# A change to a kernel

A Trainium2 kernel in Tile for eight cores. Each change is traced through the code before it is run; then its result is given, and at the end why.

## The inputs

From the reference program:

~~~python
kernel_name = 'mk_cond_resid_d4_seqx_r2_5446cb'
~~~

The reference program's inputs, by name, type and shape, before any split over the cores:

~~~text
x: bfloat16 [32, 128, 2048]
cond_128: bfloat16 [32, 128]
fside_S_0: bfloat16 [128]
L0_cond_weight: bfloat16 [128, 32, 9]
L0_cond_c_weight: bfloat16 [128, 128]
L1_cond_W0: bfloat16 [128, 128]
L1_cond_b0: bfloat16 [128]
L1_cond_W1: bfloat16 [128, 128]
L1_cond_b1: bfloat16 [128]
L1_cond_W2: bfloat16 [128, 8]
L1_cond_b2: bfloat16 [8]
L1_cond_weight: bfloat16 [8, 128, 128, 1]
L1_cond_bias_k: bfloat16 [8, 128]
L2_cond_W0: bfloat16 [128, 128]
L2_cond_b0: bfloat16 [128]
L2_cond_W1: bfloat16 [128, 128]
L2_cond_b1: bfloat16 [128]
L2_cond_W2: bfloat16 [128, 8]
L2_cond_b2: bfloat16 [8]
L2_cond_weight: bfloat16 [8, 128, 128, 1]
L2_cond_bias_k: bfloat16 [8, 128]
L3_cond_weight: bfloat16 [128, 32, 9]
L3_cond_c_weight: bfloat16 [128, 128]
~~~

## The kernel

This version passes the check below.

~~~python
from concourse import mybir
from concourse.libnrt import PhysicalAddress, logical_to_physical_core_id
import concourse.replica_groups as rg
BF = mybir.dt.bfloat16
F32 = mybir.dt.float32
ACT = mybir.ActivationFunctionType
ALU = mybir.AluOpType
AX = mybir.AxisListType
XA = 104
Z_CUTS = [0, 102, 307, 512]
PIECES = [(0, Z_CUTS[k], Z_CUTS[k + 1]) for k in range(3)] + [(b, lo, hi) for b in (1, 2, 3) for lo, hi in ((0, 255), (255, 512))]
GROUPS = ((0,), (1,), (2, 3), (4, 5, 6, 7))
PARTS = ((1,) * 9, (1,) * 9, (2, 2, 2, 2, 2, 2, 2, 2, 1), (2, 3, 3, 3, 3, 3, 3, 2, 1))
JOBS = []
for parts in PARTS:
    js = []
    for i, (b, lo, hi) in enumerate(PIECES):
        cuts = [lo + (hi - lo) * k // parts[i] for k in range(parts[i] + 1)]
        js += [(i, b, c0, c1) for c0, c1 in zip(cuts, cuts[1:])]
    JOBS.append(js)
def store_order():
    ready = [0.0, 2.9, 7.6, 12.6, 17.4, 23.0, 28.9, 32.8, 35.9]
    links = ((0.0, 0.0), (1.0, 0.002), (1.0, 0.0124), (1.5, 0.021))
    order = []
    for gi, (lag, rate) in enumerate(links):
        free = 0.0
        for j, (i, b, m0, m1) in enumerate(JOBS[gi]):
            free = max(free, ready[i]) + rate * (m1 - m0)
            order.append((free + lag, i, gi, j))
    return [(gi, j) for t, i, gi, j in sorted(order)]
ENG = mybir.EngineType
def input_shard_spec():
    b = ("core_a", "core_b", "hbm")
    return {"x": (b, None, None), "cond_128": (b, None)}
def kernel(tc, ins, outs):
    nc = tc.nc
    out = outs[0]
    NB = 4
    with (
        tc.sbuf_pool(name="const", bufs=1) as cp,
        tc.sbuf_pool(name="work", bufs=2) as wp,
        tc.psum_pool(name="psm", bufs=8) as psm,
        nc.allow_non_contiguous_dma(reason="small transposed loads"),
    ):
      with tc.manual_schedule(engines={ENG.PE, ENG.DVE, ENG.Activation, ENG.Pool, ENG.SP}):
        V_, A_ = "V", "A"
        cT = cp.tile([128, NB], BF, name="cT")
        W0 = [cp.tile([128, 128], BF, name=f"W0_{l}") for l in (0, 1)]
        W1 = [cp.tile([128, 128], BF, name=f"W1_{l}") for l in (0, 1)]
        KW = [cp.tile([128, 8, 128], BF, name=f"KW_{l}") for l in (0, 1)]
        br0 = [cp.tile([1, 128], BF, name=f"br0_{l}") for l in (0, 1)]
        br1 = [cp.tile([1, 128], BF, name=f"br1_{l}") for l in (0, 1)]
        bk = [cp.tile([128, 128], BF, name=f"bk_{l}") for l in (0, 1)]
        W2 = cp.tile([128, 2, 8], BF, name="W2")
        br2x = cp.tile([1, 2, 128], BF, name="br2x")
        W2x = cp.tile([128, 2, 128], BF, name="W2x")
        h2p = cp.tile([128, 24], BF, name="h2p")
        onep = cp.tile([1, 24], BF, name="onep")
        craw = [cp.tile([128, 288], BF, name=f"craw{i}") for i in range(2)]
        cw = [cp.tile([128, 128], BF, name=f"cw{i}") for i in range(2)]
        frow = cp.tile([1, 128], BF, name="frow")
        xs = [cp.tile([128, 2048], BF, name=f"x{b}") for b in range(NB)]
        ident = cp.tile([128, 128], BF, name="ident")
        ones = cp.tile([1, 128], BF, name="ones")
        onesm = cp.tile([128, 128], BF, name="onesm")
        warm = cp.tile([128, 512], BF, name="warm")
        dummy = cp.tile([128, 8], F32, name="dummy")
        wpad = [cp.tile([128, 16, 32], BF, name=f"wpad{i}") for i in range(2)]
        E = cp.tile([128, 2, 4, 16], BF, name="E")
        xp = [cp.tile([128, 4, 514], BF, name=f"xp{i}") for i in range(2)]
        x3 = [cp.tile([128, 4, 514], BF, name=f"x3{i}") for i in range(2)]
        yt = [cp.tile([128, 4, 512], BF, name=f"y{i}") for i in range(2)]
        eyes = cp.tile([128, 32], BF, name="eyes")
        R = cp.tile([128, 16], BF, name="R")
        irep = cp.tile([128, 4, 128], BF, name="irep")
        TT = [cp.tile([128, 12, 128], BF, name=f"TT{i}") for i in range(2)]
        VB = cp.tile([128, 8], F32, name="VB")
        Z = [cp.tile([128, 2048], BF, name=f"z{b}") for b in range(NB)]
        L = lambda l, n: ins[f"L{l + 1}_cond_{n}"]
        def load(eng, t, s):
            eng.dma_start(out=t, in_=s)
        nc.vector.memset(ident[:], 0.0)
        nc.vector.memset(warm[:], 0.0)
        nc.vector.memset(dummy[:], 0.0)
        nc.scalar.activation(out=dummy[:, 0:4], in_=dummy[:, 4:8], func=ACT.Gelu)
        for t, n in ((br0, "b0"), (br1, "b1")):
            for l in (0, 1):
                load(nc.gpsimd, t[l][:], L(l, n)[:].unsqueeze(0))
        load(nc.gpsimd, craw[0][:], ins["L0_cond_weight"][:, :, :].rearrange("o i t -> o (i t)"))
        load_br2 = lambda eng, l: load(eng, br2x[:, l, :].rearrange("o (k r) -> o k r", k=8),
                                       L(l, "b2")[:].unsqueeze(0).unsqueeze(2).to_broadcast([1, 8, 16]))
        load_br2(nc.gpsimd, 0)
        pair = lambda t: t[:].rearrange("p (l x) -> p l x", x=12)[:, :, 0:4]
        nc.vector.memset(h2p[:], 0.0)
        nc.vector.memset(onep[:], 0.0)
        nc.vector.memset(pair(onep), 1.0)
        nc.vector.memset(ones[:], 1.0)
        nc.vector.memset(onesm[:], 1.0)
        for i in (0, 1):
            nc.vector.memset(wpad[i][:], 0.0)
            nc.vector.memset(bk[i][:], 0.0)
        nc.gpsimd.affine_select(out=ident[:], in_=ident[:], compare_op=ALU.not_equal, fill=1.0, base=0,
                                pattern=[[-1, 128]], channel_multiplier=1)
        for l in (0, 1):
            load(nc.gpsimd, bk[l][0:128:16, :], L(l, "bias_k")[:, :])
        load(nc.sync, cT[:], ins["cond_128"][:, :].rearrange("b d -> d b"))
        for l in (0, 1):
            load(nc.sync, W0[l][:], L(l, "W0")[:, :])
        for l in (0, 1):
            load(nc.sync, W1[l][:], L(l, "W1")[:, :])
        for l in (0, 1):
            load(nc.sync, W2[:, l, :], L(l, "W2")[:, :])
        load_br2(nc.sync, 1)
        kw = lambda l: load(nc.sync, KW[l][:], L(l, "weight")[:, :, :, :].rearrange("k (r j) i one -> (k r) j (i one)", j=8))
        load(nc.sync, xs[0][:, 0:4 * XA], ins["x"][0, :, 0:4 * XA])
        kw(0)
        kw(1)
        load(nc.sync, cw[0][:], ins["L0_cond_c_weight"][:, :])
        load(nc.sync, cw[1][:], ins["L3_cond_c_weight"][:, :])
        load(nc.sync, craw[1][:], ins["L3_cond_weight"][:, :, :].rearrange("o i t -> o (i t)"))
        load(nc.sync, frow[:], ins["fside_S_0"][:].unsqueeze(0))
        load(nc.sync, xs[0][:, 4 * XA:2048], ins["x"][0, :, 4 * XA:2048])
        for b in (1, 2, 3):
            load(nc.sync, xs[b][:], ins["x"][b])
        for t in xp + x3:
            nc.vector.memset(t[:, :, 0:514:513], 0.0)
        with nc.allow_low_precision("exact 0/1 sum"):
            nc.vector.reduce_sum(out=eyes[:], in_=ident[:].rearrange("p (g i) -> p i g", g=4), axis=AX.X)
            nc.vector.reduce_sum(out=R[:], in_=ident[:].rearrange("p (k r) -> p r k", k=8), axis=AX.X)
        held = []
        def evac(e, o, i, bias=None):
            if e == V_:
                if bias is None:
                    nc.vector.tensor_copy(out=o, in_=i)
                else:
                    nc.vector.tensor_scalar(out=o, in0=i, scalar1=bias, scalar2=None, op0=ALU.add)
            elif bias is None:
                nc.scalar.copy(out=o, in_=i)
            else:
                nc.scalar.activation(out=o, in_=i, func=ACT.Identity, bias=bias)
        def fill_a(i):
            nc.vector.tensor_copy(out=wpad[i][:, 3:12, :], in_=craw[i][:].rearrange("o (i t) -> o t i", t=9))
        def fill_b(i):
            nc.vector.tensor_tensor(out=wpad[i][:, 7, :], in0=wpad[i][:, 7, :], in1=eyes[:], op=ALU.add)
        def toeplitz(i, q, e, hold=False):
            ps = psm.tile([128, 512], F32, name="ps_m")
            for k in range(3):
                si = 3 - q + 4 * k
                nc.tensor.matmul(ps[:, 128 * k:128 * k + 128], lhsT=wpad[i][:, si:si + 4, :], rhs=ident[:],
                                 start=True, stop=True)
            args = (e, TT[i][:, 3 - q:12 - q:4, :], ps[:, 0:384].rearrange("p (a b) -> p a b", a=3))
            held.append(args) if hold else evac(*args)
        cwT = cp.tile([128, 2, 128], BF, name="cwT")
        def context_turn(e):
            ps = psm.tile([128, 512], F32, name="ps_m")
            for i in (0, 1):
                nc.tensor.matmul(ps[:, 128 * i:128 * i + 128], lhsT=cw[i][:], rhs=ident[:], start=True, stop=True)
            evac(e, cwT[:].rearrange("d i o -> d (i o)"), ps[:, 0:256])
        def context_acc():
            ps = psm.tile([128, 512], F32, name="ps_m")
            for i in (0, 1):
                nc.tensor.matmul(ps[:, 4 * i:4 * i + 4], lhsT=cwT[:, i, :], rhs=cT[:], start=True, stop=False)
                nc.tensor.matmul(ps[:, 4 * i:4 * i + 4], lhsT=frow[:], rhs=ones[:, 0:4], start=False, stop=True)
            nc.vector.tensor_copy(out=VB[:], in_=ps[:, 0:8])
        def groups(n, sizes=None):
            if sizes is None:
                sizes = (4,) if n <= 128 else (2, 2) if n <= 256 else (1, 1, 1, 1)
            return [list(range(sum(sizes[:i]), sum(sizes[:i + 1]))) for i in range(len(sizes))]
        def conv(b, i, src, dst, m0, m1, engs, gs=range(4), sizes=None):
            n = m1 - m0
            for gi, ql in enumerate(groups(n, (2, 1, 1) if 128 < n <= 256 else sizes)):
                if gi not in gs:
                    continue
                ps = psm.tile([128, 512], F32, name="ps_m")
                for s, q in enumerate(ql):
                    for j in (-1, 0, 1):
                        for g in range(4):
                            sl = slice(32 * g, 32 * g + 32)
                            nc.tensor.matmul(ps[sl, s * n:s * n + n], lhsT=TT[i][:, 4 * j - q + 7, sl],
                                             rhs=src[:, g, 1 + m0 + j:1 + m1 + j], start=(j == -1), stop=(j == 1))
                evac(engs[gi % len(engs)], dst[:, ql[0]:ql[-1] + 1, m0:m1],
                     ps[:, 0:len(ql) * n].rearrange("p (q m) -> p q m", m=n), bias=VB[:, 4 * i + b:4 * i + b + 1])
        def stage_0(b, m0, m1, engs, **kw):
            conv(b, 0, xp[b % 2], yt[b % 2], m0, m1, engs, **kw)
        def stage_3(b, m0, m1, engs, **kw):
            conv(b, 1, x3[b % 2], Z[b][:].rearrange("c (m q) -> c q m", q=4), m0, m1, engs, **kw)
        def quads(w, src, a0, a1, gs=range(4), sizes=None):
            n = a1 - a0
            for gi, gl in enumerate(groups(n, sizes)):
                if gi not in gs:
                    continue
                ps = psm.tile([128, 512], F32, name="ps_m")
                for s, g in enumerate(gl):
                    for p in range(4):
                        nc.tensor.matmul(ps[32 * p:32 * p + 32, s * n:s * n + n], lhsT=w[:, 32 * g:32 * g + 32],
                                         rhs=src[:, p, a0:a1], start=True, stop=True)
                yield gl, ps
        def stage_T(b, a0, a1, engs, gs=range(4), hold=False):
            n = a1 - a0
            for gi, (gl, ps) in enumerate(quads(ident, xs[b][:].rearrange("c (m p) -> c p m", p=4), a0, a1, gs)):
                args = (engs[gi % len(engs)], xp[b % 2][:, gl[0]:gl[-1] + 1, 1 + a0:1 + a1],
                        ps[:, 0:len(gl) * n].rearrange("p (g m) -> p g m", m=n))
                if hold:
                    held.append(args)
                else:
                    evac(*args)
        def stage_M(b, a0, a1, engs, mid=None):
            n = a1 - a0
            for gi, (gl, ps) in enumerate(quads(MT[:, b, :], yt[b % 2], a0, a1, sizes=(1, 1, 1, 1) if n > 128 else None)):
                if mid is not None:
                    mid()()
                e = engs[gi % len(engs)]
                if e == V_ and len(gl) > 1:
                    nc.vector.tensor_tensor(
                        out=x3[b % 2][:, gl[0]:gl[-1] + 1, 1 + a0:1 + a1],
                        in0=ps[:, 0:len(gl) * n].rearrange("p (g m) -> p g m", m=n),
                        in1=U[:, b, gl[0]:gl[-1] + 1].unsqueeze(2).to_broadcast([128, len(gl), n]), op=ALU.add)
                else:
                    for s, g in enumerate(gl):
                        evac(e, x3[b % 2][:, g, 1 + a0:1 + a1], ps[:, s * n:s * n + n], bias=U[:, b, g:g + 1])
        N1T = cp.tile([128, 4, 128], BF, name="N1T")
        A2T = cp.tile([128, 4, 128], BF, name="A2T")
        N1 = cp.tile([128, 4, 128], BF, name="N1")
        MT = cp.tile([128, 4, 128], BF, name="MT")
        UN = cp.tile([128, 4], BF, name="UN")
        U = cp.tile([128, 4, 4], F32, name="U")
        PA = [None, None]
        def maps_mix(l):
            PA[l] = psm.tile([128, 512], F32, name="ps_m")
            for j in range(8):
                nc.tensor.matmul(PA[l][:, 64 * j:64 * j + 64], lhsT=KW[l][:, j, :],
                                 rhs=E[:, l].rearrange("p b r -> p (b r)"), start=True, stop=True)
        def mix(l, b):
            return PA[l][:].rearrange("i (j b r) -> i b r j", j=8, b=4)[:, b]
        split = lambda t: t.rearrange("i (r j) -> i r j", j=8)
        def maps_norm_a(b):
            nc.vector.scalar_tensor_tensor(out=split(N1T[:, b, :]), in0=mix(0, b), scalar=rs[:, b:b + 1],
                                           in1=split(ident[:]), op0=ALU.mult, op1=ALU.add)
        def maps_norm_b(b):
            nc.scalar.activation(out=split(A2T[:, b, :]), in_=mix(1, b), func=ACT.Copy, scale=rs[:, 4 + b:5 + b])
        def maps_turn(b0, b1, e):
            pt = psm.tile([128, 512], F32, name="ps_m")
            n = 128 * (b1 - b0)
            for b in range(b0, b1):
                nc.tensor.matmul(pt[:, 128 * (b - b0):128 * (b - b0) + 128], lhsT=N1T[:, b, :], rhs=ident[:],
                                 start=True, stop=True)
            evac(e, N1[:, b0:b1, :].rearrange("p b i -> p (b i)"), pt[:, 0:n])
        def maps_compose(b0, b1):
            pm = psm.tile([128, 512], F32, name="ps_m")
            pu = psm.tile([128, 512], F32, name="ps_m")
            n = 128 * (b1 - b0)
            for b in range(b0, b1):
                c = slice(128 * (b - b0), 128 * (b - b0) + 128)
                nc.tensor.matmul(pm[:, c], lhsT=N1[:, b, :], rhs=A2T[:, b, :], start=True, stop=False)
                nc.tensor.matmul(pm[:, c], lhsT=N1[:, b, :], rhs=ident[:], start=False, stop=True)
            for b in range(b0, b1):
                nc.tensor.matmul(pu[:, b:b + 1], lhsT=A2T[:, b, :], rhs=abb[:, b:b + 1], start=True, stop=False)
                nc.tensor.matmul(pu[:, b:b + 1], lhsT=ident[:], rhs=abb[:, 4 + b:5 + b], start=False, stop=True)
            nc.vector.tensor_copy(out=MT[:, b0:b1, :].rearrange("p b i -> p (b i)"), in_=pm[:, 0:n])
            nc.vector.tensor_copy(out=UN[:, b0:b1], in_=pu[:, b0:b1])
            return pu
        def maps_u(b0, b1, pu):
            for g in range(4):
                nc.tensor.matmul(pu[:, 16 + 4 * g + b0:16 + 4 * g + b1], lhsT=irep[:, g, :], rhs=UN[:, b0:b1],
                                 start=True, stop=True)
            return lambda: nc.vector.tensor_copy(out=U[:, b0:b1, :].rearrange("p b g -> p g b"),
                                                 in_=pu[:, 16:32].rearrange("p (g b) -> p g b", b=4)[:, :, b0:b1])
        wps = psm.tile([128, 512], F32, name="ps_m")
        def filler(*ns):
            for n in ns:
                nc.tensor.matmul(wps[:, 0:n], lhsT=warm[:, 0:128], rhs=warm[:, 0:n], start=True, stop=True)
        filler(512, 512, 512, 512, 512)
        def mlp_layer(W, br, rhs, h):
            ps = psm.tile([128, 512], F32, name="ps_m")
            for l in (0, 1):
                nc.tensor.matmul(ps[:, 4 * l:4 * l + 4], lhsT=W[l][:], rhs=rhs[l], start=True, stop=False)
                nc.tensor.matmul(ps[:, 4 * l:4 * l + 4], lhsT=br[l][:], rhs=ones[:, 0:4], start=False, stop=True)
            nc.scalar.activation(out=h, in_=ps[:, 0:8].rearrange("p (l b) -> p l b", l=2), func=ACT.Gelu)
        h1 = cp.tile([128, 2, 4], BF, name="h1")
        mlp_layer(W0, br0, [cT[:], cT[:]], h1[:])
        filler(512)
        h2 = pair(h2p)
        mlp_layer(W1, br1, [h1[:, 0, :], h1[:, 1, :]], h2)
        filler(512)
        nc.scalar.activation(out=dummy[:, 0:4], in_=h2[:, 0, :], func=ACT.Exp)
        nc.vector.tensor_copy(out=W2x[:].rearrange("d l (k r) -> d l k r", k=8),
                              in_=W2[:].unsqueeze(3).to_broadcast([128, 2, 8, 16]))
        hw = cp.tile([128, 2, 4, 8], BF, name="hw")
        nc.vector.tensor_tensor(out=hw[:], in0=h2.unsqueeze(3).to_broadcast([128, 2, 4, 8]),
                                in1=W2[:].unsqueeze(2).to_broadcast([128, 2, 4, 8]), op=ALU.mult)
        psl = psm.tile([128, 512], F32, name="ps_m")
        pso = psm.tile([128, 512], F32, name="ps_m")
        lv = psl[:, 0:64].rearrange("p (c k) -> p c k", k=8)
        for l in (0, 1):
            nc.tensor.matmul(pso[:, 0:8], lhsT=W2x[:, l, :], rhs=h2p[:, 8 * l:8 * l + 8], start=(l == 0), stop=False)
        nc.tensor.matmul(psl[:, 0:64], lhsT=onesm[:], rhs=hw[:].rearrange("p l b k -> p (l b k)"), start=True, stop=False)
        filler(256)
        nc.tensor.matmul(psl[:, 0:64], lhsT=ones[:],
                         rhs=br2x[:].rearrange("o l (k r) -> o l k r", k=8)[:, :, :, 0].unsqueeze(2).to_broadcast([1, 2, 4, 8]),
                         start=False, stop=True)
        for l in (0, 1):
            nc.tensor.matmul(pso[:, 0:8], lhsT=br2x[:, l, :], rhs=onep[:, 8 * l:8 * l + 8], start=False, stop=(l == 1))
        stage_T(0, 0, XA, (A_,), hold=True)
        fill_a(0)
        fill_b(0)
        mx = cp.tile([128, 8], F32, name="mx")
        lg = cp.tile([128, 8, 9], F32, name="lg")
        ex = cp.tile([128, 8, 9], F32, name="ex")
        eob = cp.tile([128, 8], BF, name="eob")
        sm = cp.tile([128, 8], F32, name="sm")
        rs = cp.tile([128, 8], F32, name="rs")
        abb = cp.tile([128, 8], BF, name="abb")
        nc.vector.reduce_max(out=mx[:], in_=lv, axis=AX.X)
        nc.vector.tensor_tensor(out=lg[:, :, 0:8], in0=lv, in1=mx[:].unsqueeze(2).to_broadcast([128, 8, 8]), op=ALU.subtract)
        nc.vector.tensor_tensor(out=lg[:, :, 8], in0=pso[:, 0:8], in1=mx[:], op=ALU.subtract)
        nc.scalar.activation(out=ex[:], in_=lg[:], func=ACT.Exp)
        evac(*held.pop())
        toeplitz(0, 0, A_)
        nc.vector.tensor_tensor(out=E[:].rearrange("p l b r -> p (l b) r"), in0=ex[:, :, 8:9].to_broadcast([128, 8, 16]),
                                in1=R[:].unsqueeze(1).to_broadcast([128, 8, 16]), op=ALU.mult)
        nc.gpsimd.tensor_copy(out=eob[:], in_=ex[:, :, 8])
        nc.gpsimd.tensor_copy(out=irep[:].rearrange("c g (p o) -> c g p o", p=4),
                              in_=ident[:].rearrange("c (g o) -> c g o", g=4).unsqueeze(2).to_broadcast([128, 4, 4, 32]))
        nc.vector.reduce_sum(out=sm[:], in_=ex[:, :, 0:8], axis=AX.X)
        nc.vector.reciprocal(out=rs[:], in_=sm[:])
        AV, VA = (A_, V_), (V_, A_)
        Y1 = Z_CUTS[2] + 1
        X1 = Y1 + 1
        toeplitz(0, 1, V_)
        toeplitz(0, 2, A_)
        maps_mix(0)
        toeplitz(0, 3, A_)
        maps_norm_a(0)
        fill_a(1)
        psb = psm.tile([128, 512], F32, name="ps_m")
        for l in (0, 1):
            nc.tensor.matmul(psb[:, 4 * l:4 * l + 4], lhsT=bk[l][:], rhs=eob[:, 4 * l:4 * l + 4], start=True, stop=True)
        context_turn(A_)
        maps_mix(1)
        abn = cp.tile([128, 8], F32, name="abn")
        nc.vector.tensor_tensor(out=abn[:], in0=psb[:, 0:8], in1=rs[:], op=ALU.mult)
        fill_b(1)
        maps_turn(0, 1, V_)
        maps_norm_b(0)
        nc.vector.tensor_copy(out=abb[:, 0:4], in_=abn[:, 0:4])
        nc.vector.tensor_tensor(out=abb[:, 4:8], in0=abn[:, 0:4], in1=abn[:, 4:8], op=ALU.add)
        toeplitz(1, 0, V_, hold=True)
        context_acc()
        evac(*held.pop())
        pu0 = maps_compose(0, 1)
        stage_0(0, 0, XA - 1, (A_,), sizes=(2, 2))
        maps_u(0, 1, pu0)()
        stage_T(0, XA, X1, VA)
        stage_M(0, 0, XA - 1, (V_,))
        for q in (1, 2, 3):
            toeplitz(1, q, A_)
        stage_0(0, XA - 1, Y1, VA)
        stage_3(0, 0, XA - 2, AV, sizes=(2, 2))
        stage_M(0, XA - 1, Y1, AV)
        stage_T(0, X1, 512, VA)
        stage_T(1, 0, 257, VA, gs=(0, 1))
        maps_norm_a(1)
        maps_norm_b(1)
        stage_3(0, Z_CUTS[1], Z_CUTS[2], AV)
        stage_0(0, Y1, 512, VA)
        maps_turn(1, 2, A_)
        stage_T(1, 0, 257, VA, gs=(2, 3))
        pu1 = maps_compose(1, 2)
        stage_M(0, Y1, 512, VA)
        stage_0(1, 0, 256, AV, gs=(0,))
        stage_3(0, Z_CUTS[2], 512, AV)
        maps_u(1, 2, pu1)()
        stage_0(1, 0, 256, AV, gs=(1, 2))
        stage_T(1, 257, 512, VA)
        stage_M(1, 0, 256, VA)
        stage_T(2, 0, 512, VA, gs=(0,))
        stage_0(1, 256, 512, AV, gs=(0,))
        stage_3(1, 0, 255, AV)
        stage_0(1, 256, 512, AV, gs=(1, 2))
        stage_T(2, 0, 512, AV, gs=(1, 2, 3))
        stage_M(1, 256, 512, VA)
        stage_0(2, 0, 256, AV, gs=(0,))
        maps_norm_a(2)
        maps_norm_b(2)
        stage_3(1, 255, 512, AV)
        maps_turn(2, 3, A_)
        stage_0(2, 0, 256, AV, gs=(1, 2))
        pu2 = maps_compose(2, 3)
        stage_T(3, 0, 512, AV, gs=(0, 1))
        maps_u(2, 3, pu2)()
        stage_M(2, 0, 256, VA)
        stage_0(2, 256, 512, AV, gs=(0,))
        stage_3(2, 0, 255, AV)
        maps_norm_a(3)
        maps_norm_b(3)
        stage_0(2, 256, 512, AV, gs=(1, 2))
        stage_T(3, 0, 512, AV, gs=(2, 3))
        stage_M(2, 256, 512, VA)
        maps_turn(3, 4, A_)
        stage_0(3, 0, 256, AV, gs=(0,))
        stage_3(2, 255, 512, AV, gs=(0, 1))
        pu3 = maps_compose(3, 4)
        stage_0(3, 0, 256, AV, gs=(1, 2))
        stage_3(2, 255, 512, AV, gs=(2, 3))
        maps_u(3, 4, pu3)()
        stage_M(3, 0, 256, VA)
        stage_0(3, 256, 512, AV)
        stage_3(3, 0, 255, AV)
        stage_M(3, 256, 512, VA)
        stage_3(3, 255, 512, AV)
        jobs = [[(b, 4 * m0, 4 * m1) for i, b, m0, m1 in js] for js in JOBS]
        recv = [None] + [[cp.tile([128, len(GROUPS[gi]), c1 - c0], BF, name=f"r{gi}_{j}")
                          for j, (b, c0, c1) in enumerate(jobs[gi])] for gi in (1, 2, 3)]
        base = [0, 0, len(jobs[1]), len(jobs[1]) + len(jobs[2])]
        outr = out.rearrange("(r b) c n -> b c r n", b=NB)
        with tc.collective(replica_groups=[list(range(8))], shared_outs=[t[:] for l in recv[1:] for t in l],
                           sems=base[3] + len(jobs[3])) as cc:
            for arm in tc.SwitchCoreId([mybir.EngineType.Pool, mybir.EngineType.SP], n=128):
                r = arm.logical % 8
                tphys = logical_to_physical_core_id(arm.logical - r)
                pa = PhysicalAddress.from_phys(tphys)
                if r == 0:
                    cc.wait_entry_barrier(synchronizes=[recv[1][0][:]])
                    for gi, j in store_order():
                        b, c0, c1 = jobs[gi][j]
                        g = GROUPS[gi]
                        if gi == 0:
                            nc.sync.dma_start(out=out[b, :, c0:c1], in_=Z[b][:, c0:c1])
                        else:
                            cc.wait_inc(cc.sems[base[gi] + j], len(g) * (8 if gi == 3 else 16), acquire=[recv[gi][j][:]])
                            nc.sync.dma_start(out=outr[b, :, g[0]:g[-1] + 1, c0:c1], in_=recv[gi][j][:])
                else:
                    gi = 1 if r == 1 else 2 if r < 4 else 3
                    mask = rg.get_dma_mask_from_physical(arm.pa.phys, tphys)
                    for j, (b, c0, c1) in enumerate(jobs[gi]):
                        cc.remote_dma(recv[gi][j][:, r - GROUPS[gi][0], :], Z[b][:, c0:c1],
                                      remote_sem=cc.sems[base[gi] + j],
                                      pid=pa.pnc, routing_id=pa.rid, dma_engine_mask=mask)
~~~

## The check

Each version is built for the chip and then run in the instruction-level simulator with its race detector on. The run must end, and the outputs must be finite and agree with the reference within bounds. A version can fail by a data race, a semaphore race, a deadlock, NaN or inf, wrong values, a read of memory that it has not written, or a refusal by the build. The simulator fills memory that was never written with NaN and refuses most reads of bytes that still belong to an earlier tile. Tile gives a tile its slot at its first write; tiles of one tag take their slots in the order in which the code first writes them, while other ready work may be reordered; a deadlock over slots is found when the kernel is built. The race detector takes semaphore waits and drains, with what follows from them, as order. Queue order serves between TensorE's matmuls and transposes, except in the row-tile case below; on another engine it does not order a compute instruction's write after an earlier compute instruction's read, whatever the distance. It also counts as data races, when nothing orders them, two engines on one PSUM bank and 32-partition quadrant, reads included; two matmuls from different row tiles of one tiling mode into one bank and quadrant; and two Pool instructions in which different Q7 cores both read or both write the same 16 partitions, the cores being counted from each operand's start partition. A wait on an engine's compute instruction covers its earlier compute instructions. Most reads of SBUF or PSUM bytes last written under another tensor's name are refused, padding included.

## Change 1, to the kernel above

~~~diff
--- before.py
+++ after.py
@@ -6,8 +6,8 @@
 ACT = mybir.ActivationFunctionType
 ALU = mybir.AluOpType
 AX = mybir.AxisListType
-XA = 104
-Z_CUTS = [0, 102, 307, 512]
+XA = 130
+Z_CUTS = [0, 128, 320, 512]
 PIECES = [(0, Z_CUTS[k], Z_CUTS[k + 1]) for k in range(3)] + [(b, lo, hi) for b in (1, 2, 3) for lo, hi in ((0, 255), (255, 512))]
 GROUPS = ((0,), (1,), (2, 3), (4, 5, 6, 7))
 PARTS = ((1,) * 9, (1,) * 9, (2, 2, 2, 2, 2, 2, 2, 2, 1), (2, 3, 3, 3, 3, 3, 3, 2, 1))
@@ -314,7 +314,8 @@
         nc.vector.tensor_tensor(out=lg[:, :, 0:8], in0=lv, in1=mx[:].unsqueeze(2).to_broadcast([128, 8, 8]), op=ALU.subtract)
         nc.vector.tensor_tensor(out=lg[:, :, 8], in0=pso[:, 0:8], in1=mx[:], op=ALU.subtract)
         nc.scalar.activation(out=ex[:], in_=lg[:], func=ACT.Exp)
-        evac(*held.pop())
+        while held:
+            evac(*held.pop(0))
         toeplitz(0, 0, A_)
         nc.vector.tensor_tensor(out=E[:].rearrange("p l b r -> p (l b) r"), in0=ex[:, :, 8:9].to_broadcast([128, 8, 16]),
                                 in1=R[:].unsqueeze(1).to_broadcast([128, 8, 16]), op=ALU.mult)
@@ -346,7 +347,8 @@
         nc.vector.tensor_tensor(out=abb[:, 4:8], in0=abn[:, 0:4], in1=abn[:, 4:8], op=ALU.add)
         toeplitz(1, 0, V_, hold=True)
         context_acc()
-        evac(*held.pop())
+        while held:
+            evac(*held.pop(0))
         pu0 = maps_compose(0, 1)
         stage_0(0, 0, XA - 1, (A_,), sizes=(2, 2))
         maps_u(0, 1, pu0)()
~~~

### Trace

1. The diff, in order.
   - Hunk 1: `XA` goes from 104 to 130, and `Z_CUTS` becomes [0, 128, 320, 512]. This moves the split `xs[0]` loads, the batch-0 ranges of `xp`, `yt`, `x3` and `Z`, `Y1` and `X1`, the group sizes under tag `ps_m`, and the widths of the first three pieces in `PIECES`, `JOBS` and `recv`.
   - Hunk 2: after `ex`, one `evac(*held.pop())` becomes a draining loop in list order.
   - Hunk 3: the same loop stands after `context_acc()`.

2. Loads. `xs[0][:, 0:4 * XA]` is 0:520 and the second is 520:2048, so all columns are loaded. The first `stage_T(0, 0, 130)` reads columns `4m+p` up to 4·129+3 = 519, inside the first load.

3. Is every held tile evacuated? With n = 130, `groups` returns (2, 2), so `stage_T(..., hold=True)` appends two entries, of 260 fp32 columns each, within 512. A single pop would have left one. `while held: evac(*held.pop(0))` emits both on ScalarE, to `xp[0][:, 0:2, 1:131]` and `[:, 2:4, 1:131]`. At the second place only `toeplitz(1, 0, V_, hold=True)` has appended, so that loop runs once.

4. Can the extra held tile deadlock on slots? First writes run: `wps` 1, two MLP tiles 2 and 3, `psl` 4, `pso` 5, T tiles 6 and 7, `toeplitz(0, 0)` 8. All eight fit before any reuse. `toeplitz(0, 1)` is the ninth; `wps` had its last filler before the softmax, and the MLP tiles were read by the Gelus. The held evacuations wait only for `ex` ahead of them on ScalarE, which waits for `lg` and the `psl`/`pso` matmuls, all earlier on TensorE. No cycle forms.

5. `stage_0(0, 0, 129, (A_,), sizes=(2, 2))`: n = 129 satisfies `128 < n <= 256`, so the sizes become (2, 1, 1): three tiles, the widest 258 columns. `gs=range(4)` admits indices 0 to 2, so all q values are made. The j = 1 read ends at column 130, written in step 3; j = -1 begins at pad column 0, cleared by `t[:, :, 0:514:513]`. `pu0`, `PA[0]` and `PA[1]` stay live meanwhile, leaving five slots; the three tiles drain on ScalarE without needing `maps_u`, so TensorE proceeds.

6. `stage_M(0, 0, 129, (V_,))`: n now exceeds 128, so the sizes are (1, 1, 1, 1). `len(gl) > 1` is false, and the VectorE branch becomes `tensor_scalar` with `bias=U[:, 0, g:g+1]`. That operand is an fp32 [128, 1] written by the `maps_u(0, 1, pu0)()` copy before it, and one PSUM input is legal. It computes the same addition. x3 columns 1..129 are written.

7. `stage_3(0, 0, 128, AV, sizes=(2, 2))`: n = 128 fails `128 < n`, so (2, 2) stands, 256 columns a tile. It reads x3 columns 0..129, all written. Z for m 0:128 meets `Z_CUTS[1]` = 128 = XA - 2.

8. The later ranges, with `Y1` = 321 and `X1` = 322.
   - `stage_T(0, 130, 322)`: n = 192, two tiles of 384; xp 131..322.
   - `stage_0(0, 129, 321)`: reads xp 129..322, present.
   - `stage_M(0, 129, 321)`: x3 130..321.
   - `stage_3(0, 128, 320)`: reads x3 128..321, present.
   - `stage_T(0, 322, 512)`: xp 323..512. `stage_0(0, 321, 512)` reads 321..513, the last being the pad.
   - `stage_M(0, 321, 512)` and `stage_3(0, 320, 512)` finish x3 and Z with no gap.

9. Does any bank overflow or collide? The widest tile uses 384 columns in these ranges, and each `ps_m` tile has a whole bank. The column tiles of conv and quads use distinct quadrants with the full contraction, so no row tiles arise.

10. Collective jobs. Piece 0 splits in group 3 at 0, 64, 128; piece 1 at 128, 192, 256, 320; piece 2 likewise at 64. Sender slices and `recv` shapes both come from `JOBS`, so they match. Job counts stay, so semaphore indices stay; the wait amounts depend on `gi` and the group's length, not width. The first three group-1 tiles total 1024+1536+1536 = 4096 bytes against 816+1640+1640 = 4096, so space does not grow.

11. Could a changed `store_order` hang? Core 0 only reorders waits on separate semaphores; the senders wait for no store, so any order ends.

12. The riskiest new accesses are the two held T tiles; the draining loop closes them, and the halo reads of steps 5 to 8 land on written columns. No fault is found, so the forecast is a pass.

Verdict before the run: it passes the check (chance of passing: 92 in 100).

### Result

The version passed the check.

## Why change 1 passed

A near version read memory that it had not written, or went out of bounds:

~~~text
concourse.bass_interp.WorkerFailure: Worker process crashed during simulation: 1 (exit code 1), 2 (exit code 1), 3 (exit code 1), 4 (exit code 1), 5 (exit code 1), 6 (exit code 1), 7 (exit code 1), 8 (exit code 1)
Worker 1 raised RuntimeError: Attempt to read data for sbuf tensor xp0_140 (id: 41) accessed memory that's partially uninitialized
(The other workers' errors are in this exception's `raised`, and on stderr.)
~~~

From that version to this one:

~~~diff
--- before.py
+++ after.py
@@ -315,5 +315,6 @@
         nc.vector.tensor_tensor(out=lg[:, :, 8], in0=pso[:, 0:8], in1=mx[:], op=ALU.subtract)
         nc.scalar.activation(out=ex[:], in_=lg[:], func=ACT.Exp)
-        evac(*held.pop())
+        while held:
+            evac(*held.pop(0))
         toeplitz(0, 0, A_)
         nc.vector.tensor_tensor(out=E[:].rearrange("p l b r -> p (l b) r"), in0=ex[:, :, 8:9].to_broadcast([128, 8, 16]),
@@ -347,5 +348,6 @@
         toeplitz(1, 0, V_, hold=True)
         context_acc()
-        evac(*held.pop())
+        while held:
+            evac(*held.pop(0))
         pu0 = maps_compose(0, 1)
         stage_0(0, 0, XA - 1, (A_,), sizes=(2, 2))
~~~

With `XA = 130`, `stage_T(0, 0, XA, (A_,), hold=True)` covers n = 130. `groups` then returns `(2, 2)` where n = 104 gave `(4,)`, so `held` gets two entries, for `xp[0][:, 0:2, 1:131]` and `[:, 2:4, 1:131]`. The rule, from the code, is that every held `stage_T` entry must be emitted before `stage_0(0, 0, XA - 1, ...)` reads all four groups. `while held: evac(*held.pop(0))` does this after `ex`.

The near version's first `evac(*held.pop())` took the last entry, groups 2 and 3. `toeplitz(1, 0, V_, hold=True)` then appended, and the second pop took that newer entry. Groups 0 and 1 were never copied before the convolution. Only columns 0 and 513 of those groups had been written, by the `t[:, :, 0:514:513]` memset. The message says `xp0_140` was read "partially uninitialized". The likely read is the g = 0, j = -1 matmul of `stage_0`, over columns 0 to 128.

The first loop already empties the list here, so the second finds only the Toeplitz entry. In the original kernel one T entry made each single pop sufficient. The remaining batch-0 ranges meet without gaps, and the run passed.

On a chip. No chip run of this version is shown, and a pass in the simulator leaves that open.

The trace in hindsight. The forecast was right. Step 3 decided it: two held T entries, both emitted by the loop, and its "A single pop would have left one" is what the near version's failure bears out.

Step 4 is false in "`psl` 4, `pso` 5": the `pso` matmuls with `W2x` are written before the first `psl` matmul, so `pso` is the fourth first write and `psl` the fifth. The count of eight tiles up to `toeplitz(0, 0)` is unaffected.

The recounted halo reads, bank widths and 4096-byte receive totals stand. Step 11 is false in saying that core 0 "reorders" its waits: worked through with both sets of cuts, `store_order` gives the same sequence of `(gi, j)`, and only the slices of the first three pieces change width. The pass settles the doubt about a slot deadlock in the build.

To carry over. When a size change can alter how many groups a staging helper defers, count the entries appended to the list and match each to a pop, in order, before the first reader of its destination.
